# A change to a kernel

A Trainium2 kernel in raw Bass. Each change is traced through the code before it is run; then its result is given, and at the end why.

## The inputs

The reference program's inputs, by name, type and shape:

~~~text
x: float32 [3125, 128]
src: int32 [53125]
dst: int32 [53125]
edge_weight: float32 [53125]
L0_gnn_Wl: float32 [4, 128, 128]
L0_gnn_bl: float32 [4, 128]
L0_gnn_Wr: float32 [4, 128, 128]
L0_gnn_ln_w: float32 [4, 128]
L0_gnn_ln_b: float32 [4, 128]
L1_gnn_W: float32 [128, 128]
L1_gnn_b: float32 [128]
L2_gnn_Wq: float32 [128, 128]
L2_gnn_Wk: float32 [128, 128]
L2_gnn_Wv: float32 [128, 128]
L2_gnn_Wo: float32 [128, 128]
L2_gnn_bo: float32 [128]
L2_gnn_bn1_g: float32 [128]
L2_gnn_bn1_b: float32 [128]
L2_gnn_bn2_g: float32 [128]
L2_gnn_bn2_b: float32 [128]
L2_gnn_W1: float32 [128, 256]
L2_gnn_b1: float32 [256]
L2_gnn_W2: float32 [256, 128]
L2_gnn_b2: float32 [128]
L3_gnn_W: float32 [128, 128]
L3_gnn_b: float32 [128]
~~~

## The kernel

This version passes the check below. Parts that the changes do not touch are left out, as marked.

~~~python
import numpy as np
import concourse.bass as bass
from concourse import mybir
from contextlib import ExitStack, contextmanager
fp32, fp16, bf16, i32 = mybir.dt.float32, mybir.dt.float16, mybir.dt.bfloat16, mybir.dt.int32
ALU = mybir.AluOpType
ACT = mybir.ActivationFunctionType
AX = mybir.AxisListType
N, E, C = 3125, 53125, 128
HEADS, HD = 8, 16
TILE = 125
NT = N // TILE
LANES = 128
CH = -(-E // LANES)
CHP = CH + 24
ROWS, ROWG = 104, CH // 104
NO_NODE = 4000.0
BWN = 25
BW = N // BWN
BKEYS = BWN * NT
SA = 13
BHALF = SA * BWN
BK = 5
AK = 2
DS = 5
DW = 4 * BWN
CHUNK_OFF = 60000
BLK = 500
NBLK = N // BLK
EPS = 1e-5
GRP = 4
NG = CH // GRP
VW = C + HEADS
def tile_edge(t, side):
    p = t / NT
    return E * p + side * 5.0 * (E * p * (1.0 - p)) ** 0.5
def group_tiles(g):
    first, last = g * GRP * LANES, (g + 1) * GRP * LANES
    lo = min([t for t in range(NT) if tile_edge(t + 1, 1) > first] + [NT - 1])
    hi = max(t for t in range(NT) if tile_edge(t, -1) < last)
    return list(range(lo, hi + 1))
GTILES = [group_tiles(g) for g in range(NG)]
assert max(len(ts) for ts in GTILES) <= 2
# ... lines 44 to 49 stand in the diff
class Steps:
    def __init__(self, eng, sem):
        self.eng, self.sem, self.n, self.base = eng, sem, 0, 0
    def done(self, ins):
        ins.then_inc(self.sem, 1)
        self.n += 1
    def wait(self):
        self.eng.wait_ge(self.sem, self.base + self.n)
    def run(self, ins):
        self.done(ins)
        self.wait()
    @contextmanager
    def loop(self, count, per):
        n0, base0 = self.n, self.base
        with self.eng.Fori(0, count) as i:
            self.base = base0 + i * per
            yield i
            assert self.n - n0 == per, (self.n - n0, per)
        self.base = base0
        self.n = n0 + per * count
def load_registers(nc, engine, row, hi, in_range=None):
    _, vals = nc.values_load_multi_w_load_instructions(row, engines=[engine], min_val=0, max_val=hi,
                                                       skip_runtime_bounds_check_because=in_range)
    return vals
def build(nc, x, src, dst, Wl, bl, Wr, ln_w, ln_b, W1g, b1g, Wq, Wk, Wv, Wo, bo, bn1_g, bn1_b,
          bn2_g, bn2_b, W1, b1, W2, b2, W3g, b3g, out):
    ET = mybir.EngineType
    V, S, G, T = nc.vector, nc.scalar, nc.gpsimd, nc.tensor
    dram = lambda name, shape, dt: nc.dram_tensor(name, shape, dt, kind="Internal").ap()
    deg_d = dram("deg_d", (N,), fp32)
    build_table_d = dram("build_table_d", (BW, 4), i32)
    key_d = dram("key_d", (LANES, CHP), fp32)
    sl_d = dram("sl_d", (LANES, CHP), fp32)
    wt_d = dram("wt_d", (C, 10, C), fp32)
    srcidx_d = dram("srcidx_d", (LANES, CHP), i32)
    dstf_d = dram("dstf_d", (LANES, CHP), fp32)
    reldst_d = dram("reldst_d", (LANES, CHP), fp32)
    win_table_d = dram("win_table_d", (1, 128), i32)
    kv_d = dram("kv_d", (N, 2 * C), fp32)
    q_d = dram("q_d", (N, C), fp32)
    counts_d = dram("counts_d", (TILE, (NT - SPILL) * N), fp16)
    ctx = ExitStack()
    with ctx:
        def sb(name, shape, dt, scope=ctx):
            return scope.enter_context(nc.sbuf_tensor(name, shape, dt))
        def sem(name):
            return ctx.enter_context(nc.semaphore(name))
        ps = [ctx.enter_context(nc.psum_tensor(f"bank{i}", [128, 512], fp32)) for i in range(8)]
        ident = sb("ident", [128, 128], fp32)
        alpha = sb("alpha", [128, 8], fp32)
        inv_alpha = sb("inv_alpha", [128, 8], fp32)
        ident_a = sb("ident_a", [128, 5, TILE], bf16)
        eps_t = sb("eps_t", [128, 1], fp32)
# ... lines 103 to 108 left out
        with s1:
# ... lines 110 to 166 left out
            with nc.Block() as block:
                @block.sync
                def _(sp):
                    for rows, arr in ((dst_rows, dst), (src_rows, src)):
                        n3 = (ROWG - 1) * ROWS * LANES
                        sp.dma_start(rows[:, 0:ROWG - 1, :],
# ... lines 173 to 175 left out
                        sp.dma_start(rows[0:full, ROWG - 1, :],
                                     arr[n3:n3 + full * LANES].rearrange("(r p) -> r p", p=LANES)).then_inc(edges_in, 16)
                        rest = E - n3 - full * LANES
                        sp.dma_start(rows[full:full + 1, ROWG - 1, 0:rest],
# ... lines 180 to 308 left out
                def _(pe):
# ... lines 310 to 316 left out
                    for p, rows in ((4, dst_rf), (5, src_rf)):
                        for g in range(ROWG):
                            last = T.transpose(ps[p][:, g * ROWS:(g + 1) * ROWS], rows[:, g, :], ident[0:ROWS, 0:ROWS])
# ... lines 320 to 329 left out
        counts_all = sb("counts_all", [128, NT * N + 3], fp16)
        counts = counts_all[0:TILE, 0:NT * N].rearrange("p (s d) -> p s d", s=NT)
        s2 = ExitStack()
        with s2:
# ... lines 334 to 352 left out
            def late_columns(row, shape, dt=fp32):
                n = int(np.prod(shape))
                at0 = row * N + N - 1125 + (row * N + N - 1125) % 2
                view = counts_all[:, at0:at0 + 2 * n].bitcast(dt)
# ... lines 357 to 398 left out
            with nc.Block() as block:
# ... lines 400 to 427 left out
                def _(dve):
# ... lines 429 to 464 left out
                    def keys(j, w, r, first):
# ... lines 466 to 473 left out
                        if r == 3 and not isinstance(j, int):
                            add_degrees(j - 1, DW)
                    with dve.If(total <= BW):
                        over_windows(dve, ET.DVE, keys)
                        add_degrees(BW // 4 - 1, DW)
                        add_degrees(BW // 4, N - BW // 4 * DW)
                    with dve.Else():
# ... lines 481 to 496 left out
                        add_degrees(BW // 4, N - BW // 4 * DW)
                @block.tensor
                def _(pe):
# ... lines 500 to 509 left out
                    def count(j, w, r, _first):
# ... lines 511 to 514 left out
                        for k in range(BK):
                            pe.wait_ge(pair_ready, w * BK + k + 2)
                            for o, cols in ((a, slice(0, BHALF)), (b, slice(BHALF, BKEYS))):
# ... lines 518 to 520 left out
                        if r == 1 and not isinstance(j, int):
# ... lines 522 to 538 left out
                    with pe.If(total <= BW):
# ... lines 540 to 542 left out
                        degrees(BW // 4, N - BW // 4 * DW)
                    with pe.Else():
# ... lines 545 to 552 left out
                        degrees(BW // 4, N - BW // 4 * DW)
                @block.scalar
                def _(act):
# ... lines 556 to 576 left out
                    def step(j, w, r, first):
                        if not (isinstance(w, int) and w == BW - 1):
# ... lines 579 to 583 left out
                        prepare(0, 0, first[0])
                        over_windows(act, ET.Activation, step, ahead=1)
                    with act.Else():
                        act.wait_ge(windows_out, 32)
                        with act.Fori(0, BW // 2) as j:
                            evacuate(j * 2, 0)
                            evacuate(j * 2 + 1, 1)
                        evacuate(BW - 1, 0)
        PER = {
            "sage": dict(agg_done=1, agg_scaled=1, xt_done=1, xt_copied=1, y_done=1, y_free=1, stats_ready=1,
                         std_ready=1, z_ready=1, relu_ready=1, parts_ready=1, ln_step=3, x0_in=0, out_done=0),
            "sage_res": dict(agg_done=1, agg_scaled=1, xt_done=1, xt_copied=1, y_done=1, y_free=1, stats_ready=2,
                             std_ready=2, z_ready=2, relu_ready=2, parts_ready=1, ln_step=6, x0_in=16, out_done=0),
            "message": dict(agg_done=1, agg_scaled=1, xt_done=0, xt_copied=0, y_done=1, y_free=1, stats_ready=1,
                            std_ready=1, z_ready=2, relu_ready=2, parts_ready=1, ln_step=4, x0_in=0, out_done=0),
            "final": dict(agg_done=1, agg_scaled=1, xt_done=1, xt_copied=1, y_done=1, y_free=1, stats_ready=1,
                          std_ready=1, z_ready=1, relu_ready=1, parts_ready=0, ln_step=4, x0_in=0, out_done=16),
        }
        KINDS = ["sage", "sage", "sage", "sage_res", "message", "final"]
        PIN = [0, 1, 0, 1, 0, 1]
        W_AGG = [0, 1, 2, 3, 8, 9]
        W_SELF = [4, 5, 6, 7, None, 9]
        SEMS = {name: sem(name) for name in PER["sage"]}
        FROM_ONE = ("agg_scaled", "y_free", "y_done", "xt_copied", "out_done")
        def at(name, l, b, k=0):
            before = sum((NBLK + 1) * PER[KINDS[m]][name] for m in range(l)) + (name in FROM_ONE)
            return before + k + b * PER[KINDS[l]][name]
        def wait_before_last(eng, name, l, b):
            if not (isinstance(b, int) and l == b == 0):
                eng.wait_ge(SEMS[name], at(name, l, b) - 1)
        def pipeline(eng, l, early, late, start=None, between=None):
            q = BLK // TILE
            first, second = l % 2, (l + 1) % 2
            if start:
                start()
            else:
                early(0, q, first)
            with eng.Fori(0, NBLK // 2 - 1) as j:
                early(j * 2 + 1, q, second)
                late(j * 2, q, first)
                early(j * 2 + 2, q, first)
                late(j * 2 + 1, q, second)
            early(NBLK - 1, q, second)
            late(NBLK - 2, q, first)
            early(NBLK, (N - NBLK * BLK) // TILE, first)
            late(NBLK - 1, q, second)
            if between:
                between()
            late(NBLK, (N - NBLK * BLK) // TILE, first)
        def over_blocks(eng, body):
            with eng.Fori(0, NBLK) as b:
                body(b, BLK // TILE)
            body(NBLK, (N - NBLK * BLK) // TILE)
# ... lines 637 to 642 stand in the diff
        deg_step = sem("deg_step")
        def layers(ls):
            sl = ExitStack()
            with sl:
                t = lambda name, shape, dt: sb(name, shape, dt, sl)
                tag = f"_{ls[0]}"
                q = BLK // TILE
                agg_sb = t("agg_sb" + tag, [C, BLK], fp32)
                xt_sb = t("xt_sb" + tag, [C, BLK], fp32)
                z = t("z" + tag, [TILE, q, C], fp32)
                u = t("u" + tag, [TILE, q, C], fp32)
                stats = t("stats" + tag, [TILE, q, 6], fp32)
                mv = t("mv" + tag, [TILE, q, 2], fp32)
                std = t("std" + tag, [TILE, q], fp32)
                rstd = t("rstd" + tag, [TILE, q], fp32)
                lnw = t("lnw" + tag, [TILE, C], fp32)
                lnb = t("lnb" + tag, [TILE, C], fp32)
                x0 = t("x0" + tag, [TILE, q, C], fp32) if 3 in ls else None
                wt = t("wt" + tag, [C, 2, C], fp32)
                ones3 = t("ones3" + tag, [3, TILE], bf16)
                bias = t("bias" + tag, [3, C], fp32)
                bias_rest = t("bias_rest" + tag, [3, C], fp32)
                bias_part = t("bias_part" + tag, [3, 3, C], bf16)
                bias_row = t("bias_row" + tag, [3, C], bf16)
                bias_rows = t("bias_rows" + tag, [3, q, C], bf16)
                bias_step = sem("bias_step" + tag)
                layer_in = sem("layer_in" + tag)
                stats_taken = sem("stats_taken" + tag)
                agg_ps, xt_ps, y_ps = ps[0:2], ps[2:4], ps[4:6]
                LOADS = {"sage": 5, "sage_res": 5, "message": 2, "final": 3}
                loaded = lambda l: 16 * sum(LOADS[KINDS[m]] for m in ls if m <= l)
                w_S = lambda name: SEMS[name]
                with nc.Block() as block:
                    @block.tensor
                    def _(pe):
                        def sums(l, b, nt, p, sources=range(NT)):
                            pin, w = parts[PIN[l]], nt * TILE
# ... lines 680 to 687 stand in the diff
                                    last = T.matmul(agg_ps[p][:, 0:w], pin[:, s, part, :], counts[:, s, bass.ds(b * BLK, w)],
                                                    start=(s + part == 0), stop=(s + part == NT))
                            if sources[-1] < NT - 1:
                                return
                            last.then_inc(w_S("agg_done"), 1)
                            if W_SELF[l] is not None:
                                wait_before_last(pe, "xt_copied", l, b)
                                for j in range(nt):
                                    for part in range(2):
                                        last = T.matmul(xt_ps[p][:, j * TILE:(j + 1) * TILE], pin[:, b * q + j, part, :],
                                                        ident_a[0:TILE, min(l, 4), :], start=(part == 0), stop=(part == 1))
                                last.then_inc(w_S("xt_done"), 1)
                        def project(l, b, nt, p):
                            own = W_SELF[l] is not None
                            wait_before_last(pe, "y_free", l, b)
                            pe.wait_ge(layer_in, loaded(l))
                            if own:
                                pe.wait_ge(bias_step, BIAS_STEPS * (ls.index(l) + 1))
                                T.matmul(y_ps[p][0:TILE, 0:nt * C], ones3[:, :],
                                         bias_rows[:, 0:nt, :].rearrange("p j c -> p (j c)"), start=True, stop=False, skip_group_check=True)
                                pe.wait_ge(w_S("xt_copied"), at("xt_copied", l, b, 1))
                            pe.wait_ge(w_S("agg_scaled"), at("agg_scaled", l, b, 1))
                            for j in range(nt):
                                y = y_ps[p][0:TILE, j * C:(j + 1) * C]
                                cols = slice(j * TILE, (j + 1) * TILE)
                                if own:
                                    T.matmul(y, xt_sb[:, cols], wt[:, 1, :], start=False, stop=False, skip_group_check=True)
                                last = T.matmul(y, agg_sb[:, cols], wt[:, 0, :], start=not own, stop=True, skip_group_check=own)
                            last.then_inc(w_S("y_done"), 1)
                        if ls[0] == 0:
                            pe.sem_inc(w_S("y_done"), 1)
                        ahead = 4 * q
                        for l in ls:
                            pipeline(pe, l, lambda b, nt, p: sums(l, b, nt, p), lambda b, nt, p: project(l, b, nt, p),
                                     (lambda: sums(l, 0, q, l % 2, range(ahead, NT))) if l > ls[0] else None,
                                     (lambda: sums(l + 1, 0, q, (l + 1) % 2, range(ahead))) if l < ls[-1] else None)
                    @block.scalar
                    def _(act):
                        def take_own(l, b, nt, p):
                            if W_SELF[l] is not None:
                                w = nt * TILE
                                act.wait_ge(w_S("xt_done"), at("xt_done", l, b, 1))
                                act.wait_ge(w_S("y_done"), at("y_done", l, b))
                                S.copy(xt_sb[:, 0:w], xt_ps[p][:, 0:w]).then_inc(w_S("xt_copied"), 1)
                        def finish(l, b, nt, p):
                            pout, kind = parts[1 - PIN[l]], KINDS[l]
                            tiles = bass.ds(b * q, nt)
                            z_, u_ = z[:, 0:nt, :], u[:, 0:nt, :]
                            def std_of(k):
                                act.wait_ge(w_S("stats_ready"), at("stats_ready", l, b, k))
                                S.activation(std[:, 0:nt], mv[:, 0:nt, 1], ACT.Sqrt, bias=eps_t[0:TILE, 0:1]).then_inc(w_S("std_ready"), 1)
                            if kind == "sage":
                                std_of(1)
# ... lines 741 to 746 left out
                            if kind == "final":
# ... lines 748 to 755 left out
                            if kind != "final":
# ... lines 757 to 763 left out
                    def _(dve):
# ... lines 765 to 779 left out
                        def finish(l, b, nt, p):
                            pin, pout, kind = parts[PIN[l]], parts[1 - PIN[l]], KINDS[l]
# ... lines 782 to 799 left out
                            if kind != "final":
# ... lines 801 to 813 left out
                                dve.wait_ge(w_S("x0_in"), at("x0_in", l, b, 16))
                                dve.wait_ge(w_S("relu_ready"), at("relu_ready", l, b, 1))
                                st.run(V.tensor_tensor(u_, u_, x0[:, 0:nt, :], ALU.add))
                            if kind == "message":
                                dve.wait_ge(w_S("parts_ready"), at("parts_ready", l, b))
                                for j in range(nt):
                                    last = V.scalar_tensor_tensor(z[:, j, :], lnw[:, :], has_edge[:, bass.ds(b * q + j, 1)], y(j),
                                                                  ALU.mult, ALU.add)
                                last.then_inc(w_S("z_ready"), 1)
                                V.memset(stats[:, 0, 0:1], 0.0).then_inc(w_S("y_free"), 1)
                            if kind in ("message", "final"):
                                dve.wait_ge(w_S("relu_ready"), at("relu_ready", l, b, 1))
                                if kind == "final":
                                    V.memset(stats[:, 0, 0:1], 0.0).then_inc(w_S("y_free"), 1)
                                    dve.wait_ge(w_S("out_done"), at("out_done", l, b))
                                st.run(V.tensor_tensor(z_, pin[:, tiles, 0, :], pin[:, tiles, 1, :], ALU.add))
                                st.run(V.scalar_tensor_tensor(u_, z_, 1.0 / ALPHA_LN, u_, ALU.mult, ALU.add))
                            statistics(lambda j: u[:, j, :], PER[kind]["std_ready"])
                            normalize(lambda j: u[:, j, :]).then_inc(w_S("z_ready"), 1)
                            if kind == "final":
                                return
                            dve.wait_ge(w_S("relu_ready"), at("relu_ready", l, b, 2))
                            V.scalar_tensor_tensor(pout[:, tiles, 1, :], z_, ALPHA_LN, pout[:, tiles, 0, :],
                                                   ALU.mult, ALU.subtract).then_inc(w_S("parts_ready"), 1)
                        if ls[0] == 0:
                            dve.sem_inc(w_S("agg_scaled"), 1)
                            dve.sem_inc(w_S("y_free"), 1)
                        V.memset(ones3[:, :], 1.0)
                        for n, l in enumerate(ls):
                            if KINDS[l] == "message":
                                dve.wait_ge(deg_cols, 16)
                                V.tensor_scalar(has_edge[:, :], has_edge[:, :], 1.0, None, ALU.min).then_inc(has_edge_ready, 1)
                                dve.wait_ge(has_edge_ready, 1)
                            dve.wait_ge(layer_in, loaded(l))
                            if W_SELF[l] is not None:
                                bias_st = Steps(dve, bias_step)
                                bias_st.n = BIAS_STEPS * n
                                part = [bias_part[:, i, :] for i in range(3)]
                                bias_st.run(V.tensor_copy(part[0], bias[:, :]))
                                bias_st.run(V.tensor_tensor(bias_rest[:, :], bias[:, :], part[0], ALU.subtract))
                                bias_st.run(V.tensor_copy(part[1], bias_rest[:, :]))
                                bias_st.run(V.tensor_tensor(bias_rest[:, :], bias_rest[:, :], part[1], ALU.subtract))
                                bias_st.run(V.tensor_copy(part[2], bias_rest[:, :]))
                                bias_st.run(V.tensor_scalar(bias_row[:, :], part[0], ident[0:3, 0:1], None, ALU.mult))
                                for i in (1, 2):
                                    bias_st.run(V.scalar_tensor_tensor(bias_row[:, :], part[i], ident[0:3, i:i + 1], bias_row[:, :],
                                                                   ALU.mult, ALU.add))
                                bias_st.run(V.tensor_copy(bias_rows[:, :, :], bias_row[:, :].unsqueeze(1).to_broadcast([3, q, C])))
                                assert bias_st.n == BIAS_STEPS * (n + 1)
                            pipeline(dve, l, lambda b, nt, p: scale(l, b, nt, p), lambda b, nt, p: finish(l, b, nt, p))
                    @block.sync
                    def _(sp):
                        if ls[0] == 0:
# ... lines 867 to 874 stand in the diff
                            sp.dma_start(wt[:, 0, :], wt_d[:, W_AGG[l], :]).then_inc(layer_in, 16)
                            if W_SELF[l] is None:
                                sp.dma_start(lnw[:, :], b1g.unsqueeze(0).to_broadcast([TILE, C])).then_inc(layer_in, 16)
                            else:
                                sp.dma_start(wt[:, 1, :], wt_d[:, W_SELF[l], :]).then_inc(layer_in, 16)
                                sp.dma_start(bias[:, :], (bl[l, :] if l < 4 else b3g).unsqueeze(0).to_broadcast([3, C])).then_inc(layer_in, 16)
                            if l < 4:
                                sp.dma_start(lnw[:, :], ln_w[l, :].unsqueeze(0).to_broadcast([TILE, C])).then_inc(layer_in, 16)
                                sp.dma_start(lnb[:, :], ln_b[l, :].unsqueeze(0).to_broadcast([TILE, C])).then_inc(layer_in, 16)
                            if l == 0:
# ... lines 885 to 891 stand in the diff
                                    sp.dma_start(x0[:, 0:nt, :], x[bass.ds(b * BLK, nt * TILE), :].rearrange("(t p) c -> p t c", p=TILE)
                                                 ).then_inc(w_S("x0_in"), 16)
                                over_blocks(sp, body)
                            if KINDS[l] == "final":
                                def body(b, nt):
                                    sp.wait_ge(w_S("z_ready"), at("z_ready", l, b, 1))
                                    sp.dma_start(out[bass.ds(b * BLK, nt * TILE), :].rearrange("(t p) c -> p t c", p=TILE),
                                                 z[:, 0:nt, :]).then_inc(w_S("out_done"), 16)
                                over_blocks(sp, body)
                                sp.wait_ge(w_S("out_done"), at("out_done", l, NBLK, 16))
        layers([0, 1, 2, 3, 4])
        arena_at = [SPILL * N + 16 - (SPILL * N) % 16]
        def carve(shape, dt=fp32):
            lanes, dims = shape[0], shape[1:]
            n = 2 * int(np.prod(dims))
            view = counts_all[0:lanes, arena_at[0]:arena_at[0] + n].bitcast(dt)
            arena_at[0] += n + (-n) % 16
            assert arena_at[0] <= NT * N + 3
            names = "abcde"[:len(dims)]
            if len(dims) == 1:
                return view
            return view.rearrange(f"p ({' '.join(names)}) -> p {' '.join(names)}", **{k: d for k, d in zip(names, dims)})
        Q = carve([TILE, NT + 1, C])
        acc = carve([TILE, NT + 1, VW])
        arena_mid = arena_at[0]
        x2 = parts[1]
        def transposed(pe, out_ps, tiles, nt):
            for j in range(nt):
                for part in range(2):
                    last = T.matmul(out_ps[:, j * TILE:(j + 1) * TILE], x2[:, tiles + j, part, :], ident_a[0:TILE, 4, :],
                                    start=(part == 0), stop=(part == 1))
            return last
        def blocks():
            for b in range(NBLK + 1):
                yield b, b * BLK, min(BLK, N - b * BLK), b * (BLK // TILE), min(BLK, N - b * BLK) // TILE
        def column(ap):
            return ap.unsqueeze(1)
        wo = sb("wo", [C, C], fp32)
        bcol6 = sb("bcol6", [C, 11], fp32)
        cols_in = sem("cols_in")
        s5 = ExitStack()
        with s5:
            t = lambda name, shape, dt: sb(name, shape, dt, s5)
            RING = 4
            kv = carve([LANES, RING, GRP, 2 * C])
            prod = carve([LANES, GRP, C])
            VA = [carve([LANES, GRP, VW]) for _ in range(2)]
            ohT = [carve([TILE, 2, GRP, LANES]) for _ in range(2)]
            oh16 = parts_all[0][:, :, :, :].rearrange("p t h c -> p (t h c)")[:, 0:4 * GRP * 2 * TILE].rearrange(
                "p (r k n) -> p r k n", r=4, k=GRP)
            oh32 = [t(f"oh32_{i}", [LANES, GRP, 2 * TILE], fp32) for i in range(2)]
            iota_n = t("iota_n", [LANES, 2 * TILE], fp16)
            ident_h = t("ident_h", [LANES, LANES], fp16)
# ... lines 945 to 949 left out
            dst_l = t("dst_l", [LANES, CH], fp32)
            qidx = t("qidx", [LANES, CH], i32)
            qidx_f = t("qidx_f", [LANES, CH], fp32)
            win_start = t("win_start", [LANES, NT], fp32)
            rel_all = t("rel_all", [LANES, NT], fp32)
            att_in = sem("att_in")
            acc_step = sem("acc_step")
            q_out_done = sem("q_out_done")
            att_consts = sem("att_consts")
            kv_in = [sem(f"kv_in{i}") for i in range(RING)]
            pool_waits = sem("pool_waits")
            prod_ready = sem("prod_ready")
            score_sum = sem("score_sum")
            score_ready = sem("score_ready")
            a_ready = sem("a_ready")
            va_ready = sem("va_ready")
            oh_ready = sem("oh_ready")
            tr_done = sem("tr_done")
            ohT_ready = sem("ohT_ready")
            qe_done = sem("qe_done")
            oh32_ready = sem("oh32_ready")
            seg_done = sem("seg_done")
            tile_taken = sem("tile_taken")
            gen_idx = sem("gen_idx")
            gen_in = sem("gen_in")
            gen_score = sem("gen_score")
            gen_a = sem("gen_a")
            gen_oh = sem("gen_oh")
            gen_seg = sem("gen_seg")
            gen_added = sem("gen_added")
            arena_at[0] = arena_mid
            s4 = ExitStack()
            with s4:
                wkvq = carve([C, 3, C])
                hn_T = [carve([C, BLK]) for _ in range(2)]
                x2T = parts_all[0][:, :, :, :].rearrange("p t h c -> p (t h c)").bitcast(fp32)
                kv_out = [carve([TILE, 4, 2 * C]) for _ in range(2)]
                bst = carve([C, NBLK + 1, 6])
                bmv = carve([C, 2])
                bcol = carve([C, 8])
                bn_in = sem("bn_in")
                xb_done = sem("xb_done")
                xb_taken = sem("xb_taken")
                xb_stats = sem("xb_stats")
                bn_step = sem("bn_step")
                bn_var = sem("bn_var")
                bn_std = sem("bn_std")
                bn_ready = sem("bn_ready")
                hn_ready = sem("hn_ready")
                qkv_done = sem("qkv_done")
                kv_copied = sem("kv_copied")
                q_copied = sem("q_copied")
                kv_out_done = [sem("kv_out_done0"), sem("kv_out_done1")]
# ... lines 1003 to 1009 stand in the diff
                        for i, w in enumerate((Wk, Wv, Wq)):
                            sp.dma_start(wkvq[:, i, :], w).then_inc(bn_in, 16)
                        sp.dma_start(bcol[:, 0:1], column(bn1_g)).then_inc(bn_in, 16)
                        sp.dma_start(bcol[:, 1:2], column(bn1_b)).then_inc(bn_in, 16)
                        for b, d0, w, t0, nt in blocks():
                            sp.wait_ge(kv_copied, t0 + nt)
                            sp.dma_start(kv_d[d0:d0 + w, :].rearrange("(t p) c -> p t c", p=TILE),
                                         kv_out[b % 2][:, 0:nt, :]).then_inc(kv_out_done[b % 2], 16)
                        sp.wait_ge(kv_out_done[0], 16 * (NBLK // 2 + 1))
                        sp.wait_ge(kv_out_done[1], 16 * (NBLK // 2))
                    @block.gpsimd
                    def _(pool):
                        G.iota(iota_n[:, :], pattern=[[1, 2 * TILE]], base=0, channel_multiplier=0,
# ... lines 1023 to 1029 stand in the diff
                    def _(pe):
                        for b, d0, w, t0, nt in blocks():
                            if b >= 2:
                                pe.wait_ge(xb_taken, b - 1)
                            transposed(pe, ps[b % 2], t0, nt).then_inc(xb_done, 1)
                        for b, d0, w, t0, nt in blocks():
                            if b == 0:
                                pe.wait_ge(bn_in, 80)
                            pe.wait_ge(hn_ready, b + 1)
                            for j in range(nt):
                                tile = t0 + j
                                hn = hn_T[b % 2][:, j * TILE:(j + 1) * TILE]
                                if tile >= 3:
                                    pe.wait_ge(kv_copied, tile - 2)
                                    pe.wait_ge(q_copied, tile - 2)
                                T.matmul(ps[2 + tile % 3][0:TILE, 0:2 * C], hn, wkvq[:, 0:2, :].rearrange("p w c -> p (w c)"),
                                         start=True, stop=True)
                                T.matmul(ps[5 + tile % 3][0:TILE, 0:C], hn, wkvq[:, 2, :], start=True, stop=True).then_inc(qkv_done, 1)
                    @block.vector
                    def _(dve):
                        st = Steps(dve, bn_step)
                        for b, d0, w, t0, nt in blocks():
                            dve.wait_ge(xb_taken, b + 1)
                            V.bn_stats(bst[:, b, :], x2T[:, d0:d0 + w]).then_inc(xb_stats, 1)
                        dve.wait_ge(xb_stats, NBLK + 1)
                        V.bn_aggr(bmv[:, :], bst[:, :, :].rearrange("p b s -> p (b s)")).then_inc(bn_var, 1)
                        dve.wait_ge(bn_var, 1)
                        dve.wait_ge(bn_std, 1)
                        dve.wait_ge(bn_in, 80)
                        st.run(V.reciprocal(bcol[:, 3:4], bcol[:, 2:3]))
                        st.run(V.tensor_tensor(bcol[:, 4:5], bcol[:, 3:4], bcol[:, 0:1], ALU.mult))
                        st.run(V.tensor_tensor(bcol[:, 6:7], bmv[:, 0:1], bcol[:, 4:5], ALU.mult))
                        V.tensor_tensor(bcol[:, 5:6], bcol[:, 1:2], bcol[:, 6:7], ALU.subtract).then_inc(bn_ready, 1)
                        V.memset(Q[:, NT, :], 0.0)
                        V.tensor_copy(ident_h[:, :], ident[:, :])
                        dve.wait_ge(att_in, 64)
                        st = Steps(dve, acc_step)
                        st.run(V.tensor_scalar(qidx_f[:, :], dst_l[:, :], float(N - 1), None, ALU.min))
                        st.run(V.tensor_copy(qidx[:, :], qidx_f[:, :]))
                        for b, d0, w, t0, nt in blocks():
                            for j in range(nt):
                                dve.wait_ge(qkv_done, t0 + j + 1)
                                V.tensor_scalar(Q[:, t0 + j, :], ps[5 + (t0 + j) % 3][0:TILE, 0:C], 1.0 / float(np.sqrt(HD)),
                                                None, ALU.mult).then_inc(q_copied, 1)
                    @block.scalar
                    def _(act):
                        for b, d0, w, t0, nt in blocks():
                            act.wait_ge(xb_done, b + 1)
                            S.copy(x2T[:, d0:d0 + w], ps[b % 2][:, 0:w]).then_inc(xb_taken, 1)
                        act.wait_ge(bn_var, 1)
                        S.activation(bcol[:, 2:3], bmv[:, 1:2], ACT.Sqrt, bias=eps_t[:, 0:1]).then_inc(bn_std, 1)
                        act.wait_ge(bn_ready, 1)
                        act.wait_ge(xb_taken, NBLK + 1)
# ... lines 1083 to 1285 left out
                            if g:
                                take_tiles(g - 1)
                        take_tiles(NG - 1)
                    with act.Else():
                        with act.Fori(0, CH) as c:
                            act.wait_ge(gen_score, c + 1)
                            S.activation(VA[0][:, 0, C:VW], score[0][:, 0:HEADS], ACT.Exp).then_inc(gen_a, 1)
        arena_at[0] = arena_mid
        s6 = ExitStack()
        with s6:
            t = lambda name, shape, dt: sb(name, shape, dt, s6)
            wvT = [carve([C, BLK]) for _ in range(2)]
            h2T = parts_all[0][:, :, :, :].rearrange("p t h c -> p (t h c)").bitcast(fp32)
            rden = carve([TILE, NT, HEADS])
            w1 = t("w1", [C, 2 * C], fp32)
            w2 = t("w2", [C, 2, C], fp32)
            hn = t("hn", [C, BLK], fp32)
            hid = [t(f"hid{i}", [C, 2, BLK], fp32) for i in range(2)]
            arena_at[0] = (NT - 1) * N + 16 - (NT - 1) * N % 16
            u = [carve([TILE, BLK // TILE, C]) for _ in range(2)]
            bst = t("bst6", [C, NBLK + 1, 6], fp32)
            bmv = t("bmv6", [C, 2], fp32)
            bcol = bcol6
            b2_added = sem("b2_added")
            stats = t("stats6", [TILE, 4, 6], fp32)
            mv = t("mv6", [TILE, 4, 2], fp32)
            std = t("std6", [TILE, 4], fp32)
            rstd = t("rstd6", [TILE, 4], fp32)
            ff_in = sem("ff_in")
            rden_step = sem("rden_step")
            wv_ready = sem("wv_ready")
            wvt_done = sem("wvt_done")
            wvt_copied = sem("wvt_copied")
            h2_done = sem("h2_done")
            h2_copied = sem("h2_copied")
            h2_stats = sem("h2_stats")
            bn2_step = sem("bn2_step")
            bn2_var = sem("bn2_var")
            bn2_std = sem("bn2_std")
            bn2_ready = sem("bn2_ready")
            hn2_ready = sem("hn2_ready")
            hid_done = sem("hid_done")
            hid_copied = sem("hid_copied")
            ff_done = sem("ff_done")
            u_ready = sem("u_ready")
            u_stats = sem("u_stats")
            u_std = sem("u_std")
            u_normed = sem("u_normed")
            hi_ready = sem("hi_ready")
            u_step = sem("u_step")
            with nc.Block() as block:
                @block.sync
                def _(sp):
# ... lines 1339 to 1346 stand in the diff
                        pe.wait_ge(wv_ready, b + 1)
                        if b >= 2:
                            pe.wait_ge(wvt_copied, b - 1)
                        for j in range(nt):
                            last = T.transpose(ps[b % 2][:, j * TILE:(j + 1) * TILE], acc[:, t0 + j, 0:C], ident[0:TILE, 0:TILE])
                        last.then_inc(wvt_done, 1)
                    def hidden(b, w):
                        pe.wait_ge(hn2_ready, b + 1)
                        if b:
                            pe.wait_ge(hid_copied, b)
                        for j in range(2):
                            last = T.matmul(ps[4 + j][:, 0:w], w1[:, j * C:(j + 1) * C], hn[:, 0:w], start=True, stop=True)
                        last.then_inc(hid_done, 1)
                    every = list(blocks())
                    turn(0, 4, 0)
                    for b, d0, w, t0, nt in every:
                        if b < NBLK:
                            turn(b + 1, every[b + 1][4], every[b + 1][3])
                        pe.wait_ge(wvt_copied, b + 1)
                        if b >= 2:
                            pe.wait_ge(h2_copied, b - 1)
                        for j in range(nt):
                            o = ps[2 + b % 2][:, j * TILE:(j + 1) * TILE]
                            T.matmul(o, wo[:, :], wvT[b % 2][:, j * TILE:(j + 1) * TILE], start=True, stop=False)
                            for part in range(2):
                                last = T.matmul(o, x2[:, t0 + j, part, :], ident_a[0:TILE, 4, :], start=False, stop=(part == 1))
                        last.then_inc(h2_done, 1)
                    pe.wait_ge(ff_in, 32)
                    hidden(0, BLK)
                    for b, d0, w, t0, nt in every:
                        if b < NBLK:
                            hidden(b + 1, every[b + 1][2])
                        pe.wait_ge(hid_copied, b + 1)
                        if b >= 2:
                            pe.wait_ge(u_ready, b - 1)
                        for j in range(nt):
                            y = ps[6 + b % 2][0:TILE, j * C:(j + 1) * C]
                            cols = slice(j * TILE, (j + 1) * TILE)
                            T.matmul(y, hid[b % 2][:, 0, cols], w2[:, 0, :], start=True, stop=False)
                            T.matmul(y, hid[b % 2][:, 1, cols], w2[:, 1, :], start=False, stop=False)
                            last = T.matmul(y, h2T[:, d0 + j * TILE:d0 + (j + 1) * TILE], ident[:, :], start=False, stop=True)
                        last.then_inc(ff_done, 1)
                @block.scalar
                def _(act):
                    act.wait_ge(b2_added, 1)
                    every = list(blocks())
                    def copy_turned(b, w):
                        act.wait_ge(wvt_done, b + 1)
                        if b >= 2:
                            act.wait_ge(h2_done, b - 1)
                        S.copy(wvT[b % 2][:, 0:w], ps[b % 2][:, 0:w]).then_inc(wvt_copied, 1)
                    copy_turned(0, BLK)
                    for b, d0, w, t0, nt in every:
# ... lines 1400 to 1489 left out
def kernel(**inputs):
# ... lines 1491 to 1498 left out
    out = nc.dram_tensor("out", (N, C), fp32, kind="ExternalOutput").ap()
    build(nc, *args, out)
    return run_bass_kernel_spmd(nc, [arrays], core_ids=[0]).results[0]["out"]
~~~

## The check

Each version is built for the chip and then run in the instruction-level simulator with its race detector on. The run must end, and the outputs must be finite and agree with the reference within bounds. A version can fail by a data race, a semaphore race, a deadlock, NaN or inf, wrong values, a read of memory that it has not written, or a refusal by the build. The simulator fills memory that was never written with NaN and refuses most reads of bytes that still belong to an earlier tile.

## Change 1, to the kernel above

~~~diff
--- before.py
+++ after.py
@@ -44,6 +44,7 @@
 FIRST_OF = [min(g for g in range(NG) if t in GTILES[g]) for t in range(NT)]
 LAST_OF = [max(g for g in range(NG) if t in GTILES[g]) for t in range(NT)]
 SPILL = 15
+SPRAY = (slice(0, 112), slice(112, TILE))
 ALPHA_LN = 4096.0
 LN_BOUND = 11.4
 FIRSTS_CLAMPED = "a first chunk is a minimum over chunk numbers from 0, and at most CH - 1 by its last step"
@@ -637,6 +638,7 @@
         BIAS_STEPS = 9
         counts_saved = sem("counts_saved")
         counts_back = sem("counts_back")
+        last_back = sem("last_back")
         deg_stored = sem("deg_stored")
         deg_cols = sem("deg_cols")
         has_edge_ready = sem("has_edge_ready")
@@ -680,8 +682,8 @@
                             if sources[0] == 0:
                                 wait_before_last(pe, "agg_scaled", l, b)
                             for s in sources:
-                                if KINDS[l] == "final" and s == NT - 1 and isinstance(b, int) and b == 0:
-                                    pe.wait_ge(counts_back, 32)
+                                if KINDS[l] == "final" and s in (SPILL, NT - 1) and isinstance(b, int) and b == 0:
+                                    pe.wait_ge(counts_back if s == SPILL else last_back, 32)
                                 if l > ls[0] and s % q == 0:
                                     pe.wait_ge(w_S("parts_ready"), at("parts_ready", l - 1, s // q, 1))
                                 for part in range(2):
@@ -867,8 +869,9 @@
                             sp.sem_inc(w_S("out_done"), 1)
                             sp.dma_start(deg_d.unsqueeze(0), inv_deg[0:1, 0:N]).then_inc(deg_stored, 16)
                         else:
-                            sp.dma_start(counts_all[0:TILE, (NT - 1) * N:NT * N],
-                                         counts_d[:, (NT - 1 - SPILL) * N:(NT - SPILL) * N]).then_inc(counts_back, 16)
+                            for rows in SPRAY:
+                                sp.dma_start(counts_all[rows, (NT - 1) * N:NT * N],
+                                             counts_d[rows, (NT - 1 - SPILL) * N:(NT - SPILL) * N]).then_inc(last_back, 16)
                         for l in ls:
                             if l > ls[0]:
                                 sp.wait_ge(w_S("parts_ready"), at("parts_ready", l, 0))
@@ -885,7 +888,8 @@
                                 sp.wait_ge(deg_stored, 16)
                                 sp.dma_start(has_edge[:, :], deg_d.rearrange("(t p) -> p t", p=TILE), allow_slow_non_contiguous=True
                                              ).then_inc(deg_cols, 16)
-                                sp.dma_start(counts_d, counts_all[0:TILE, SPILL * N:NT * N]).then_inc(counts_saved, 16)
+                                for rows in SPRAY:
+                                    sp.dma_start(counts_d[rows, :], counts_all[rows, SPILL * N:NT * N]).then_inc(counts_saved, 16)
                             if KINDS[l] == "sage_res":
                                 def body(b, nt):
                                     sp.wait_ge(w_S("parts_ready"), at("parts_ready", l, b))
@@ -1003,7 +1007,7 @@
                 with nc.Block() as block:
                     @block.sync
                     def _(sp):
-                        sp.wait_ge(counts_saved, 16)
+                        sp.wait_ge(counts_saved, 32)
                         for tile, source in ((wtab[0:1, :], win_table_d), (srcidx[:, :], srcidx_d), (reldst[:, :], reldst_d),
                                              (dst_l[:, :], dstf_d[:, 0:CH])):
                             sp.dma_start(tile, source).then_inc(att_in, 16)
@@ -1023,7 +1027,7 @@
                                allow_small_or_imprecise_dtypes=True)
                         G.iota(win_start[:, :], pattern=[[-TILE, NT]], base=0, channel_multiplier=0,
                                allow_small_or_imprecise_dtypes=True)
-                        pool.wait_ge(counts_saved, 16)
+                        pool.wait_ge(counts_saved, 32)
                         G.memset(acc[:, :, :], 0.0)
                         G.memset(oh32[1][:, :, :], 0.0)
                     @block.tensor
@@ -1339,8 +1343,9 @@
                     sp.dma_start(w1[:, :], W1).then_inc(ff_in, 16)
                     sp.dma_start(w2[:, :, :], W2.rearrange("(j f) c -> f j c", j=2)).then_inc(ff_in, 16)
                     sp.wait_ge(h2_copied, NBLK + 1)
-                    sp.dma_start(counts_all[0:TILE, SPILL * N:(NT - 1) * N], counts_d[:, 0:(NT - 1 - SPILL) * N]).then_inc(counts_back, 16)
-                    sp.wait_ge(counts_back, 16)
+                    for rows in SPRAY:
+                        sp.dma_start(counts_all[rows, SPILL * N:(NT - 1) * N],
+                                     counts_d[rows, 0:(NT - 1 - SPILL) * N]).then_inc(counts_back, 16)
                 @block.tensor
                 def _(pe):
                     def turn(b, nt, t0):
~~~

### Trace

1. Hunks in order.
- `SPRAY = (slice(0, 112), slice(112, TILE))`: a row split, 112 and 13 rows.
- `last_back = sem("last_back")`: one new semaphore, held by `ctx`.
- `sums`: the tensor engine now waits at s = 15 on `counts_back` and at s = 24 on `last_back`, both for 32.
- Sync queue at the start of `layers([5])`: tile 24 of `counts_all` comes back by two DMAs on `last_back`.
- Sync queue in layer 0: the save to `counts_d` becomes two DMAs on `counts_saved`.
- Sync and gpsimd in the s4 block: waits on `counts_saved` go from 16 to 32.
- s6 sync: tiles 15 to 23 come back by two DMAs on `counts_back`; `sp.wait_ge(counts_back, 16)` is removed.

2. Does the row split cover everything exactly once? Rows 0..111 and 112..124 make 125 = TILE, with no overlap. In the save, columns `SPILL * N:NT * N` = 46875:78125, 31250 elements, equal to the width of `counts_d`, (25-15)*3125. In the restore, 46875:75000 is 28125 wide, from `0:(NT - 1 - SPILL) * N` = 0:28125. The last tile is 75000:78125 from 28125:31250. Shapes agree and all bytes return to their own columns.

3. Are the pieces legal DMAs? The partition is dim 0 of each SBUF side, and inside a partition the run is contiguous: 62500, 56250 or 6250 bytes. By the Trainium skill's page on DMA, the engine count k is the largest divisor up to 16, so 112 rows use 16 engines and 13 rows use 13, against 5 for 125 rows. Descriptor counts are far below 65535. fp16 starts are multiples of 2 bytes. No SBUF is added. The printed semaphores number near a hundred; the ones in left-out lines are not visible, and one more is small against the 256 on the core, of which some are reserved.

4. Semaphore arithmetic. `counts_saved`: two increments of 16 give 32, and both printed waits ask for 32. `counts_back`: the s6 pair gives 32; the old second contributor in `layers([5])` now feeds `last_back`, so 32 is reached only by the s6 pair. `last_back`: 32. Could a wait pass on partial counts of two DMAs in flight? The skill warns that a smaller threshold can be met by a mix of two DMAs; here every wait asks for the whole total, so only full completion of both satisfies it. That closes a semaphore race on printed lines. Waits in left-out lines, if any, cannot be traced.

5. Does the removed wait leave a reader of the restored tiles unguarded? The readers are the layer 5 matmuls, `counts[:, s, bass.ds(b * BLK, w)]`. `layers([5])` has l = ls[0], so `start` is None and the first trip is `early(0, q, first)`, with b the integer 0 and `sources` = range(25). At s = 0..14 the tiles lie below column 46875 and were never carved. At s = 15 the condition `s in (SPILL, NT - 1)` holds and the engine waits `counts_back` >= 32 before its matmul. Tiles 16..23 follow on the same engine. At s = 24 it waits `last_back` >= 32. Middle trips have b = j*2+1 or j*2+2, which are not integers and need no wait, since the engine has already passed both. The last trips, b = 5 and 6, likewise come later on that engine. For layers 0 to 4 the kind is not "final", so neither wait is issued.

6. Can those waits lock up? In s6 the restore waits only on `h2_copied` >= 7, as before, and does not depend on layer 5. The `last_back` DMAs head the layer 5 sync body, with no wait before them. So neither tensor wait closes a cycle. In the same body `out_done` still comes from the per-block stores and is untouched.

7. Does the restore in flight collide with anything in s6, or after its block? It writes columns 46875:75000. Arena start: 46875 % 16 = 11, so 46880; `Q`, `acc`, `wvT` and `rden` lie from there. `acc` is read by the turns, `wvT` by the matmuls into ps[2 + b % 2]; those finish before `h2_done`, which the copies counted by `h2_copied` follow. The printed code shows no later read of these. `u` begins at 75000 + 16 - 8 = 75008, beyond the restored columns, so feed-forward work can go on beside the DMA. `x2` and `h2T` sit in the parts buffers, and `hid`, `w1`, `w2` are separate tensors.

8. After s6 exits, the layer 5 tensors are allocated by `sb`, possibly over `hid` or `hn`, but never inside `counts_all`, which is still held. The pending DMA touches only `counts_all` and `counts_d`. `last_back` overwrites the columns where `u` was; that crossing of a block boundary existed with the same DMA position, and the removed wait was on the restore, which says nothing of `u`. The restore and the last-tile DMAs write disjoint columns, so overlap on the queue is harmless.

9. Is `counts_d` complete before it is read back? Sync itself waits `counts_saved` >= 32 in s4, ahead of both restores on that engine. That closes the DRAM read after write.

10. Is the arena overwritten while the save still reads it? Sync waits 32 before loading `wkvq` and `bcol`; gpsimd waits 32 before `G.memset(acc[:, :, :], 0.0)`; DVE reaches `V.memset(Q[:, NT, :], 0.0)` after `bn_in` 80, which follows the sync wait. `bst` is different: wkvq ends at 61376, hn_T at 63392, kv_out at 67488, so `bst` is at 67488 within the saved columns, and `V.bn_stats(bst[:, b, :], ...)` waits only `xb_taken`. No printed wait on `counts_saved` precedes it. Sync issued layer 3's `x0` loads after the save, and DVE waits on `x0_in`; with 125 rows both used five engines, and now the save uses up to sixteen. The skill grants no completion order across engines.

11. Weight of step 10: the missing wait is older than the diff, and what orders `bst` there (the block boundary, or queue order as the checker tracks it) is not in printed lines. If it is the block boundary, two DMAs at the same queue position fare as one did. The transfer is about 7.8 MB and layers 1 to 4 lie between, so in time it has long landed. It remains a residual doubt, not a traced fault.

12. Weighing: no count, shape or cycle fails. The riskiest new access is the layer 5 matmul on tiles 15 to 23 while the restore is in flight past the s6 block; it is closed by `pe.wait_ge(counts_back if s == SPILL else last_back, 32)`. The residual doubt is a data race on `bst` against the split save. The forecast is that it passes.

Verdict before the run: it passes the check (chance of passing: 86 in 100).

### Result

The version passed the check. It also gave the right result on a Trainium2 chip.

## Why change 1 passed

A near version failed with a data race:

~~~text
RaceCondition: Single-core race (core 0)
READ(counts_all) without proper synchronization with prior op WRITE(counts_all) that updates counts_back to 16, but this READ only waited on counts_back >= 0. The prior op is SDMA packets on HWDGE queue of SP (qSPDynamicHW) engines 0,1,2,3,4,5,6,7,8,9,10,11,12,13,14,15 (#78 on engine 0).
Prior Instruction I-15512 :  SP DMACopy wait:S[h2_copied]>=7 out=[dt.float16@counts_all_set+46875:[[78128, 112], [1, 28125]]] in=[dt.float16@counts_d_set:[[31250, 112], [1, 28125]]] queue=qSPDynamicHW mode=Copy oob_is_err=True cce_op=AluOpType.bypass single_packet=False ant_dge_precooked=True  update:S[counts_back]+=16
[cut]
~~~

From that version to this one:

~~~diff
--- before.py
+++ after.py
@@ -639,4 +639,5 @@
         counts_saved = sem("counts_saved")
         counts_back = sem("counts_back")
+        last_back = sem("last_back")
         deg_stored = sem("deg_stored")
         deg_cols = sem("deg_cols")
@@ -682,6 +683,6 @@
                                 wait_before_last(pe, "agg_scaled", l, b)
                             for s in sources:
-                                if KINDS[l] == "final" and s == NT - 1 and isinstance(b, int) and b == 0:
-                                    pe.wait_ge(counts_back, 64)
+                                if KINDS[l] == "final" and s in (SPILL, NT - 1) and isinstance(b, int) and b == 0:
+                                    pe.wait_ge(counts_back if s == SPILL else last_back, 32)
                                 if l > ls[0] and s % q == 0:
                                     pe.wait_ge(w_S("parts_ready"), at("parts_ready", l - 1, s // q, 1))
@@ -871,5 +872,5 @@
                             for rows in SPRAY:
                                 sp.dma_start(counts_all[rows, (NT - 1) * N:NT * N],
-                                             counts_d[rows, (NT - 1 - SPILL) * N:(NT - SPILL) * N]).then_inc(counts_back, 16)
+                                             counts_d[rows, (NT - 1 - SPILL) * N:(NT - SPILL) * N]).then_inc(last_back, 16)
                         for l in ls:
                             if l > ls[0]:
~~~

The riskiest point is layer 5's first reading of tiles 15 to 23. The change drops `sp.wait_ge(counts_back, 16)`, so sync can leave the s6 block while its restore is still in flight. The reads are `counts[:, s, bass.ds(b * BLK, w)]`, issued by the tensor engine.

`if KINDS[l] == "final" and s in (SPILL, NT - 1) and isinstance(b, int) and b == 0:` puts a wait before the first restored tile, s = 15. `counts_back` reaches 32 only from the two s6 DMAs (16 + 16). Tile 24 has its own `last_back`, also 32, so neither total can be met by the other pair.

The near version waited only at `s == NT - 1`, for `counts_back` 64. Tiles 15 to 23 were then read first. Its message names the write: start 46875 = `SPILL * N`, 112 partitions, 28125 columns, after `S[h2_copied]>=7`. The read had waited only on `counts_back >= 0`. The reader's id is cut; it is likely one of those matmuls.

The deciding rule is in the message: a read needs proper synchronization with the DMA's write, as by a wait on the semaphore the DMA updates. The Trainium skill's DMA page agrees: only the full increment means that all data landed. The message also indicates that a block's end does not complete the DMAs on the sync queue.

The trace in hindsight. The forecast was right. Step 5 decided it: the wait at s = 15 precedes the reads of tiles 15 to 23, and step 4's totals of 32 hold on recount. One statement is false, in step 11, and is taken up below. Step 2's columns, step 10's arena offsets (61376, 63392, 67488) and the 7.8 MB also recount correctly. The message confirms step 3's sixteen engines for 112 rows.

Step 11 is false in saying that what orders `bst` against the save is not in printed lines. The near message tells against the block boundary as that order, but the queue order can be read from the code. After the save, sync issues `sp.dma_start(wt[:, 0, :], wt_d[:, W_AGG[l], :]).then_inc(layer_in, 16)` for layers 1 to 4, which is 128 rows and so sixteen engines, and DVE runs `dve.wait_ge(layer_in, loaded(l))` before it reaches `bst`. By the same DMA page, when a later descriptor of an engine's queue completes, an earlier one has finished reading, so the save has read its columns by then. Step 10 weighed only the five-engine `x0` loads and missed these. The simulator pass shows no reported race there, not why. Step 7 leaned partly on left-out readers of `acc` and `rden`.

To carry over. When an issuer's wait on a restoring DMA is removed, find the consumer's first read of any restored byte and check that a wait for that DMA's full count comes before it, not just before the last tile. Where two DMA pairs restore different parts, check that each wait's total can come only from its own pair.
